# Set-up phase reworked: effective-filter matmuls start on half-loaded first-layer weights, with new DMA queues, semaphores, engine order and PSUM placement

A Trainium2 kernel in raw Bass, reviewed for correctness before it was run.

## The reference

~~~python
import numpy as np
import jax
import jax.numpy as jnp
def _softmax(x, axis=-1):
    return jax.nn.softmax(x, axis=axis)
def _gelu(x):
    return jax.nn.gelu(x, approximate=True)
def _silu(x):
    return jax.nn.silu(x)
def _sigmoid(x):
    return jax.nn.sigmoid(x)
def _layernorm(x, axis=-1, eps=1e-5):
    m = jnp.mean(x, axis=axis, keepdims=True)
    v = jnp.var(x, axis=axis, keepdims=True)
    return (x - m) / jnp.sqrt(v + eps)
def _scatter_add(tgt, idx, src, axis=0):
    return tgt.at[idx].add(src)
def _segment_sum(src, seg, n):
    return jax.ops.segment_sum(src, seg, n)
kernel_name = 'mk_conv_seq_d2_conv_nchw256_8c8d96'
def setup_inputs(seed: int = 0):
    np.random.seed(seed)
    _w = jnp.asarray
    def _rec_inputs():
        import jax
        import jax.numpy as jnp
        _gk = jax.random.key(seed)
        x = -0.0002928 + 1 * jax.random.normal(jax.random.fold_in(_gk, 1), (4, 256, 64, 64), jnp.float32)
        return x
    x = _rec_inputs()
    def _L0_conv_setup():
        import jax, jax.numpy as jnp
        import numpy as np
        from jax import lax
        B, C, H, W = (4, 256, 64, 64)
        DN = ('NCHW', 'OIHW', 'NCHW')
        key = jax.random.key(seed)
        k1, k2, k3, k4, k5 = jax.random.split(key, 5)
        x = jax.random.normal(k1, (B, C, H, W), dtype=jnp.float32)
        w1 = jax.random.normal(k2, (128, C, 7, 7), dtype=jnp.float32) * 0.02
        b1 = jax.random.normal(k3, (128,), dtype=jnp.float32) * 0.02
        w2 = jax.random.normal(k4, (49, 128, 1, 1), dtype=jnp.float32) * 0.02
        b2 = jax.random.normal(k5, (49,), dtype=jnp.float32) * 0.02
        return {'x': x, 'w1': w1, 'b1': b1, 'w2': w2, 'b2': b2}
    _L0_conv_all = _L0_conv_setup()
    _L0_conv_in = {k: v for k, v in _L0_conv_all.items() if k in ('w1', 'b1', 'w2', 'b2', )}
    del _L0_conv_all
    def _L1_conv_setup():
        import jax, jax.numpy as jnp
        import numpy as np
        EPS = 1e-05
        def _conv(x, w, stride=1, pad=0):
            return jax.lax.conv_general_dilated(x, w, window_strides=(stride, stride), padding=[(pad, pad), (pad, pad)], dimension_numbers=('NCHW', 'OIHW', 'NCHW'))
        def _bn_train(x, gamma, beta):
            mean = x.mean(axis=(0, 2, 3), keepdims=True)
            var = x.var(axis=(0, 2, 3), keepdims=True)
            xn = (x - mean) * jax.lax.rsqrt(var + EPS)
            return gamma[None, :, None, None] * xn + beta[None, :, None, None]
        key = jax.random.key(seed)
        ks = jax.random.split(key, 4)
        N, Cin, H, W = (32, 256, 56, 56)
        mid = 64
        return {'x': jax.random.normal(ks[0], (N, Cin, H, W), jnp.float32), 'w1': jax.random.normal(ks[1], (mid, Cin, 1, 1), jnp.float32), 'g1': jnp.ones((mid,), jnp.float32), 'b1': jnp.zeros((mid,), jnp.float32), 'w2': jax.random.normal(ks[2], (mid, mid, 3, 3), jnp.float32), 'g2': jnp.ones((mid,), jnp.float32), 'b2': jnp.zeros((mid,), jnp.float32), 'w3': jax.random.normal(ks[3], (4 * mid, mid, 1, 1), jnp.float32), 'g3': jnp.ones((4 * mid,), jnp.float32), 'b3': jnp.zeros((4 * mid,), jnp.float32)}
    _L1_conv_all = _L1_conv_setup()
    _L1_conv_in = {k: v for k, v in _L1_conv_all.items() if k in ('w1', 'g1', 'b1', 'w2', 'g2', 'b2', 'w3', 'g3', 'b3', )}
    del _L1_conv_all
    return {
        "x": x,
        "L0_conv_w1": _L0_conv_in["w1"],
        "L0_conv_b1": _L0_conv_in["b1"],
        "L0_conv_w2": _L0_conv_in["w2"],
        "L0_conv_b2": _L0_conv_in["b2"],
        "L1_conv_w1": _L1_conv_in["w1"],
        "L1_conv_g1": _L1_conv_in["g1"],
        "L1_conv_b1": _L1_conv_in["b1"],
        "L1_conv_w2": _L1_conv_in["w2"],
        "L1_conv_g2": _L1_conv_in["g2"],
        "L1_conv_b2": _L1_conv_in["b2"],
        "L1_conv_w3": _L1_conv_in["w3"],
        "L1_conv_g3": _L1_conv_in["g3"],
        "L1_conv_b3": _L1_conv_in["b3"],
    }
def reference(x, L0_conv_w1, L0_conv_b1, L0_conv_w2, L0_conv_b2, L1_conv_w1, L1_conv_g1, L1_conv_b1, L1_conv_w2, L1_conv_g2, L1_conv_b2, L1_conv_w3, L1_conv_g3, L1_conv_b3):
    import jax
    import jax.numpy as jnp
    def _L0_conv_ref(x, w1, b1, w2, b2):
        import jax, jax.numpy as jnp
        import numpy as np
        from jax import lax
        B, C, H, W = (4, 256, 64, 64)
        DN = ('NCHW', 'OIHW', 'NCHW')
        k = lax.conv_general_dilated(x, w1, window_strides=(1, 1), padding=[(6, 6), (6, 6)], rhs_dilation=(2, 2), dimension_numbers=DN) + b1[None, :, None, None]
        k = lax.conv_general_dilated(k, w2, window_strides=(1, 1), padding=[(0, 0), (0, 0)], dimension_numbers=DN) + b2[None, :, None, None]
        attn = jax.nn.softmax(k, axis=1)
        xp = jnp.pad(x, ((0, 0), (0, 0), (6, 6), (6, 6)))
        shifts = jnp.stack([xp[:, :, 2 * u:2 * u + x.shape[2], 2 * v:2 * v + x.shape[3]] for u in range(7) for v in range(7)], axis=1)
        return jnp.einsum('bkchw,bkhw->bchw', shifts, attn)
    def _L1_conv_ref(x, w1, g1, b1, w2, g2, b2, w3, g3, b3):
        import jax, jax.numpy as jnp
        import numpy as np
        EPS = 1e-05
        def _conv(x, w, stride=1, pad=0):
            return jax.lax.conv_general_dilated(x, w, window_strides=(stride, stride), padding=[(pad, pad), (pad, pad)], dimension_numbers=('NCHW', 'OIHW', 'NCHW'))
        def _bn_train(x, gamma, beta):
            mean = x.mean(axis=(0, 2, 3), keepdims=True)
            var = x.var(axis=(0, 2, 3), keepdims=True)
            xn = (x - mean) * jax.lax.rsqrt(var + EPS)
            return gamma[None, :, None, None] * xn + beta[None, :, None, None]
        residual = x
        h = jax.nn.relu(_bn_train(_conv(x, w1, 1, 0), g1, b1))
        h = jax.nn.relu(_bn_train(_conv(h, w2, 1, 1), g2, b2))
        h = _bn_train(_conv(h, w3, 1, 0), g3, b3)
        return jax.nn.relu(h + residual)
    def _gn(v, G=32, eps=1e-5):
        B_, C_, H_, W_ = v.shape
        g = v.reshape(B_, G, C_ // G, H_, W_)
        m = jnp.mean(g, axis=(2, 3, 4), keepdims=True)
        s = jnp.var(g, axis=(2, 3, 4), keepdims=True)
        return ((g - m) / jnp.sqrt(s + eps)).reshape(v.shape)
    def _ln_c(v, eps=1e-6):
        m = jnp.mean(v, axis=1, keepdims=True)
        s = jnp.var(v, axis=1, keepdims=True)
        return (v - m) / jnp.sqrt(s + eps)
    def _ln_t(v, eps=1e-5):
        m = jnp.mean(v, axis=-1, keepdims=True)
        s = jnp.var(v, axis=-1, keepdims=True)
        return (v - m) / jnp.sqrt(s + eps)
    def _to_tokens(v):
        B_, C_, H_, W_ = v.shape
        return v.reshape(B_, C_, H_ * W_).transpose(0, 2, 1)
    def _from_tokens(t, like):
        B_, C_, H_, W_ = like.shape
        return t.transpose(0, 2, 1).reshape(B_, C_, H_, W_)
    x = _L0_conv_ref(x, L0_conv_w1, L0_conv_b1, L0_conv_w2, L0_conv_b2)
    x = _L1_conv_ref(x, L1_conv_w1, L1_conv_g1, L1_conv_b1, L1_conv_w2, L1_conv_g2, L1_conv_b2, L1_conv_w3, L1_conv_g3, L1_conv_b3)
    return x
_drawn_inputs = setup_inputs
def setup_inputs(seed=0):
    import zlib
    import numpy as np
    out = dict(_drawn_inputs(seed))
    spreads = {'L1_conv_g1': (1.0, 0.2),
     'L1_conv_b1': (0.0, 0.1),
     'L1_conv_g2': (1.0, 0.2),
     'L1_conv_b2': (0.0, 0.1),
     'L1_conv_g3': (1.0, 0.2),
     'L1_conv_b3': (0.0, 0.1)}
    factors = {'L0_conv_b1': 8.0}
    for name, (base, spread) in spreads.items():
        noise = np.random.default_rng([zlib.crc32(name.encode()), seed]).standard_normal(out[name].shape)
        drawn = base * np.exp(spread * noise) if base else spread * noise
        out[name] = jnp.asarray(drawn.astype(out[name].dtype))
    for name, factor in factors.items():
        out[name] = (out[name] * factor).astype(out[name].dtype)
    return out
~~~

## The kernel before

This version passed the check below.

Parts that the change does not touch are left out, as marked.

~~~python
from contextlib import ExitStack
import numpy as np
import concourse.bass as bass
from concourse import mybir
F32 = mybir.dt.float32
F32R = mybir.dt.float32r
ALU = mybir.AluOpType
ACT = mybir.ActivationFunctionType
AX_X = mybir.AxisListType.X
P = 128
B, C, H, W = 4, 256, 64, 64
CB = C // P
K = 7
KK = K * K
KP = KK - 1
MID0 = 128
SH, SW = H // 2, W // 2
SPX = SH * SW
HALF = SPX // 2
HR = SH // 2
PAD = K // 2
NT = SH // 4
MID1 = 64
STEPS = 4 * B
EPS = 1e-5
PAIRS = 2 * B
XC = W + 2 * PAD + 2
XLEN = SH * XC + 6
NF = K * KP
BANK = 10 * KP
JN = SW // 4 + 1
SIG = 4 * JN * 16
TWO, ONE, MINUS, HALF1, MHALF, ZERO, INF = range(7)
TAPS = {TWO: (0, 1), ONE: (2, 3), MINUS: (4, 5), HALF1: (6, 7), MHALF: (8, 9), ZERO: (10, 11), INF: (12,)}
NW = 13
DIRECT = {0: 10, 3: 12, 4: 11}
PART, WHOLE = 0, 1
SUMS = {3: [(PART, 0, 4.0, 2, 0), (PART, 1, 4.0, 3, 1), (WHOLE, 0, 2.0, 1, 0),
# ... lines 39 to 43 left out
WHOLES = [t[1] for v in (3, 6) for t in SUMS[v] if t[0] == WHOLE]
MADE = {3: len(SUMS[3]), 6: len(SUMS[3]) + len(SUMS[6])}
WHOLE_AT = [n + 1 for n, t in enumerate(SUMS[3] + SUMS[6]) if t[0] == WHOLE]
ORDER = [(TWO, 0), (ONE, 0), (MINUS, 0), (TWO, 1), (ONE, 1), (MINUS, 1), (HALF1, 0), (MHALF, 0), (HALF1, 1), (MHALF, 1),
         (ZERO, 0), (INF, 0), (ZERO, 1), (INF, 1)]
BANKS = {TWO: 0, ONE: 1, MINUS: 2, HALF1: 1, MHALF: 2, ZERO: 0, INF: 1}
CHUNKS = len(ORDER)
NCHUNK = PAIRS * CHUNKS
RING = 5
XBUFS = 3
XT_SLOTS = 6
TBUFS = 2
SLOTS = CHUNKS // 2
LAG = 3
DRAIN = STEPS - LAG
PXB = 12 * SW
TSTRIDE = PXB + 4
PXSTRIDE = 2 * NT * TSTRIDE - 4
BANDS = P * (PXSTRIDE + 4)
WIN = 10
def window(h, t):
    return max(4 * t - PAD, HR * h), min(4 * t + 4 + PAD, HR * h + HR)
TILES = [[t for t in range(NT) if window(h, t)[0] < window(h, t)[1]] for h in range(2)]
UNITS = [(h, t) for h in range(2) for t in TILES[h]]
# ... lines 68 to 72 left out
BY_POOL = (ONE, MINUS)
# ... lines 74 to 77 left out
def build(nc, x, w1, b1, w2, b2, v1, g1, c1, v2, g2, c2, v3, g3, c3, out):
    bands = nc.dram_tensor("bands", (2 * BANDS,), F32, kind="Internal").ap()
    x1_dram = nc.dram_tensor("x1_dram", (STEPS, CB, P, SPX), F32, kind="Internal").ap()
    y1_dram = nc.dram_tensor("y1_dram", (STEPS, MID1, SPX), F32, kind="Internal").ap()
    top = ExitStack()
    with top:
        def sem(name):
            return top.enter_context(nc.semaphore(name))
        def sb(stack, name, shape, dt=F32):
            return stack.enter_context(nc.sbuf_tensor(name, shape, dt))
        ps = top.enter_context(nc.psum_tensor("ps", [P, 8, 512], F32))
        psR = [ps[:, 3, :], ps[:, 4, :]]
        psXT, psB, psU = ps[:, 5, :], ps[:, 6, :], ps[:, 7, :]
        psW = [ps[:, 3, :], ps[:, 4, :], ps[:, 7, :], ps[:, 6, :]]
        ident = sb(top, "ident", [P, P])
        gavg = sb(top, "gavg", [P, P])
        stats1 = sb(top, "stats1", [MID1, 2 * STEPS, 6])
        bn = sb(top, "bn", [P, 8])
        l0 = ExitStack()
        w_hi = sb(l0, "w_hi", [P, CB, NW, NF], F32R)
        w_lo = sb(l0, "w_lo", [P, CB, NW, NF], F32R)
        ring = sb(l0, "ring", [P, RING, 2, SIG], F32R)
        xbuf = sb(l0, "xbuf", [P, XBUFS, XLEN])
        l0e = ExitStack()
        gap = sb(l0e, "gap", [P, C])
# ... lines 103 to 181 left out
        h1s.close()
        h2_hi = sb(l1, "h2_hi", [P, 8, SPX], F32R)
        h2_lo = sb(l1, "h2_lo", [P, 8, SPX], F32R)
        x1in = sb(l1, "x1in", [P, 7, 4, SPX])
        hT = sb(l1, "hT", [P, 2, 4, 2 * P], F32R)
        l1.close()
        def x1_place(u):
            return y[:, 4:8, :] if u == 6 else x1in[:, (2, 3, 4, 5, 6, 1, None, 0)[u], :, :]
        def out_place(u):
            place = x1_place(u - 1) if u else y[:, 0:4, :]
            return place.rearrange("p i e -> p (i e)").rearrange("p (r c) -> p r c", c=W)
        zeroed, consts, masked = sem("zeroed"), sem("consts"), sem("masked")
        small_loaded, bn_loaded, w1_loaded = sem("small_loaded"), sem("bn_loaded"), [sem("w1_loaded0"), sem("w1_loaded1")]
        bands_zero, edge_done = sem("bands_zero"), sem("edge_done")
        prep_pe, prep_dve = sem("prep_pe"), sem("prep_dve")
        weff_done, whi_done, wf_done, wlo_done = sem("weff_done"), sem("whi_done"), sem("wf_done"), sem("wlo_done")
        v1_hi_done, v1_lo_done = sem("v1_hi_done"), sem("v1_lo_done")
        wmade, wsum_hi_done, wsum_lo_done = sem("wmade"), sem("wsum_hi_done"), sem("wsum_lo_done")
        x_loaded = [sem(f"x_loaded{i}") for i in range(XBUFS)]
        pads_done, a_done, b_done, c_done = sem("pads_done"), sem("a_done"), sem("b_done"), sem("c_done")
        sig_dve, sig_pool, sig_step = sem("sig_dve"), sem("sig_pool"), sem("sig_step")
        sig_hi_done, sig_lo_done, chunk_done = sem("sig_hi_done"), sem("sig_lo_done"), sem("chunk_done")
        comb_done, spilled, add_done = sem("comb_done"), sem("spilled"), sem("add_done")
        max_done, sub_done, exp_done = sem("max_done"), sem("sub_done"), sem("exp_done")
        norm_done, probs_done = sem("norm_done"), sem("probs_done")
# ... lines 207 to 237 left out
        def image_parts(q, part):
# ... lines 239 to 242 left out
            return (part,)
        def positions(flat, off, step):
            return bass.AP(tensor=flat.tensor, offset=flat.offset + off,
                           ap=[list(flat.ap[0]), [step, 4 * JN], [4 * JN * step, 8], [1, 2]])
# ... lines 247 to 250 left out
        def xflat(i):
            return xbuf[:, i % XBUFS, :]
        def made(eng, k):
            eng.wait_ge(sig_pool if chunk_of(k)[1] in BY_POOL else sig_dve, signals(k))
        def split(k, i):
            return packed(ring[:, k % RING, i, :])
# ... lines 257 to 267 left out
        def by_fours(tile):
            return tile.rearrange("p r (j f) -> p r j f", f=4)
        def wait_slot(eng, g, t):
            if g >= DRAIN:
                if g > DRAIN:
                    eng.wait_ge(unit_done, len(UNITS) * (g - 1) + last_unit(t) + 1)
                else:
                    eng.wait_ge(chunk_done, NCHUNK)
            elif t >= 4:
                eng.wait_ge(unit_done, len(UNITS) * g + last_unit(t - 4) + 1)
            elif g:
                eng.wait_ge(unit_done, len(UNITS) * (g - 1) + last_unit(t + 4) + 1)
        def band_at(g, t):
            if g >= DRAIN:
                return band2_hi[:, t, :, :], band2_lo[:, t, :, :]
            return band_hi[:, t % 4, :, :], band_lo[:, t % 4, :, :]
        def xT_pair(g, pt):
# ... lines 285 to 287 left out
            return xT_hi[:, at:at + 2, :], xT_lo[:, at:at + 2, :]
        def wait_xT(eng, g, pt):
            if g >= DRAIN:
                if g > DRAIN:
                    eng.wait_ge(unit_done, len(UNITS) * (g - 1) + last_unit(2 * pt + 1) + 1)
                else:
                    eng.wait_ge(chunk_done, NCHUNK)
                return
            before = NT * g + 2 * pt + 1 - XT_SLOTS
            if before >= 0:
                eng.wait_ge(unit_done, len(UNITS) * (before // NT) + last_unit(before % NT) + 1)
        def hT_bank(k):
            return ps[:, (0, 1, 4, 5)[k % 4], :]
# ... lines 301 to 354 left out
        def turn_bank(kind, g, i):
            return ps[:, turn_bank_at(kind, g, i), :]
        def take_bank(eng, kind, g, i):
            n = turn_of[kind, g, i]
            held = [t for t in turns[0:n] if t[3] == turns[n][3]]
            if held:
                before, gb, ib = held[-1][0:3]
                if before == "band":
                    eng.wait_ge(band_lo_done, NT * gb + ib + 1)
                elif before == "x":
                    eng.wait_ge(xT_lo_done, x_count(gb, ib))
                else:
                    eng.wait_ge(y1_done, 2 * gb + ib + 1)
            else:
                if g >= DRAIN - 1:
                    eng.wait_ge(comb_done, COMBOS * PAIRS)
            return turn_bank(kind, g, i)
        PIECES = [(0, 0, HR + 1), (1, 0, HR + 1), (0, HR + 1, SH), (1, HR + 1, SH)] + [(i, 0, SH) for i in range(2, 8)]
# ... lines 373 to 378 left out
            n, cb = u // 2, u % 2
            for h in range(2):
                sp.wait_ge(f_out, 4 * u + 2 * h + 2)
                sp.dma_start(out[n, cb * P:(cb + 1) * P, 32 * h:32 * h + 32, :],
                             out_place(u)[:, 32 * h:32 * h + 32, :]).then_inc(out_stored, 16)
        def v2_of(rows, ty):
            at = (ty % 2) * 3 * MID1
            return psR[ty // 2][rows, at:at + 3 * MID1].rearrange("p (t m) -> p t m", m=MID1)
        def v2_blocks(v):
            even, odd = slice(0, MID1), slice(MID1, P)
            return [(v[even, 0:3, even], 1), (v[even, 0:3, odd], 0), (v[even, 3:6, odd], 2),
                    (v[odd, 0:3, even], 0), (v[odd, 3:6, even], 2), (v[odd, 3:6, odd], 1)]
        @block.sync
        def _(sp):
            def load_x(i):
                if i >= 2 * PAIRS:
                    return
                n, a, cb = i // 4, (i // 2) % 2, i % 2
                if i >= XBUFS:
                    k = chunk_at((i - XBUFS) // 2, INF, (i - XBUFS) % 2)
                    sp.wait_ge(sig_dve, signals(k))
                src = x[n, cb * P:(cb + 1) * P].rearrange("p (r a) w -> p r a w", a=2)[:, :, a, :]
                sp.dma_start(xflat(i)[:, 0:SH * XC].rearrange("p (r c) -> p r c", c=XC)[:, :, 2 * PAD:2 * PAD + W], src
                             ).then_inc(x_loaded[i % XBUFS], 16)
            sp.dma_start(w2raw[:, :], w2.rearrange("k o a b -> k (o a b)")).then_inc(small_loaded, 16)
            sp.dma_start(v1raw[:, :], v1.rearrange("m c a b -> m (c a b)")).then_inc(small_loaded, 16)
            sp.dma_start(b1s[:, :], b1.rearrange("(p a) -> p a", a=1)).then_inc(small_loaded, 16)
            sp.dma_start(b2raw[:, :], b2.rearrange("(a k) -> a k", a=1)).then_inc(small_loaded, 16)
            for kb in range(CB):
                sp.dma_start(w1raw[:, kb, :, :].rearrange("p c t -> p (c t)"),
                             w1[:, kb * P:(kb + 1) * P, :, :].rearrange("o c u v -> o (c u v)")
                             ).then_inc(w1_loaded[kb], 16)
                if kb == 0:
                    for i in range(CB):
                        load_x(i)
            load_x(2)
            sp.wait_ge(zeroed, 1)
            zeros = wide.rearrange("p w r e -> p (w r e)")
            size = P * 16 * K * SW
            for at in range(0, 2 * BANDS, size):
                n = min(size, 2 * BANDS - at)
                sp.dma_start(bands[at:at + n].rearrange("(p e) -> p e", p=P), zeros[:, 0:n // P]).then_inc(bands_zero, 16)
            for g in range(2):
                for i, t in enumerate((g1, c1, g2, c2)):
                    sp.dma_start(bn[64 * g:64 * g + 64, i:i + 1], t.rearrange("(p a) -> p a", a=1)).then_inc(bn_loaded, 16)
            for i, t in enumerate((g3, c3)):
                for cb in range(CB):
                    sp.dma_start(bn[:, 4 + 2 * i + cb:5 + 2 * i + cb],
                                 t[cb * P:(cb + 1) * P].rearrange("(p a) -> p a", a=1)).then_inc(bn_loaded, 16)
            sp.wait_ge(bands_zero, 64)
            def load_xq(g, pt):
# ... lines 430 to 446 left out
            def spill(s, first):
# ... lines 448 to 450 left out
                cols = slice(1, 3) if first == 1 else slice(0, 4, 3)
                sp.dma_start(up[0:P - 2, cols, :], logit[2:P, cols, 0:3 * KP]).then_inc(spilled, 16)
                sp.dma_start(dn[2:P, cols, :], logit[0:P - 2, cols, BANK - 3 * KP:BANK]).then_inc(spilled, 16)
            def scatter(s, b):
                sp.wait_ge(probs_done, s + 1)
# ... lines 456 to 557 left out
            load_x1(5)
            sp.wait_ge(hT_ps, 16)
            sp.wait_ge(h2_lo_done, 8)
            load_x1(6)
            sp.wait_ge(sums_ps, 1)
            sp.wait_ge(bn_dve, BN3_READ)
            load_x1(7)
            for u in range(8):
                store_out(sp, u)
            sp.wait_ge(out_stored, 16 * 16)
        @block.gpsimd
        def _(pool):
            for t in (ident[:, :], gavg[:, :], up[:, :, :], dn[:, :, :], smx[:, :, :]):
                pool.memset(t, 0.0).then_inc(consts, 1)
            for t in (ones[:, :], inside[:, :, :]):
                pool.memset(t, 1.0).then_inc(consts, 1)
            pool.memset(bias[:, :], 0.0).then_inc(consts, 1)
            for c0, c1 in ((0, 2 * PAD), (2 * PAD + W, XC)):
                pool.memset(xbuf[:, :, 0:SH * XC].rearrange("p i (r c) -> p i r c", c=XC)[:, :, :, c0:c1], 0.0).then_inc(consts, 1)
            pool.memset(xbuf[:, :, SH * XC:XLEN], 0.0).then_inc(consts, 1)
            pool.wait_ge(consts, 11)
            puts = [(ident[:, :], 1.0, 0), (gavg[:, :], 0.5, 0), (gavg[:, :], 0.5, 64), (gavg[:, :], 0.5, -64)]
            for i, (t, value, off) in enumerate(puts):
                if i:
                    pool.wait_ge(masked, i)
                pool.affine_select(out=t, in_=t, compare_op=ALU.not_equal, fill=value, base=off, pattern=[[-1, P]],
                                   channel_multiplier=1).then_inc(masked, 1)
            pool.wait_ge(masked, len(puts))
            pool.memset(wide[:, :, :, :], 0.0).then_inc(zeroed, 1)
            def signal(k):
                s, point, cb = chunk_of(k)
                if point not in BY_POOL:
                    return
                pool.wait_ge(b_done, 2 * s + cb + 1)
                if k >= TBUFS:
                    pool.wait_ge(sig_lo_done, k - TBUFS + 1)
                two = pairs2.rearrange("p (m t b) -> p m t b", t=2, b=2)
                pool.tensor_tensor(whole[:, k % TBUFS, :].rearrange("p (m b) -> p m b", b=2), two[:, :, 1, :], two[:, :, 0, :],
                                   ALU.add if point == ONE else ALU.subtract).then_inc(sig_pool, 1)
            def sig_lo(k):
# ... lines 598 to 642 left out
            pool.wait_ge(corners, 4)
            pool.wait_ge(unit_done, len(UNITS) * STEPS)
            pool.wait_ge(y_done, 2 * STEPS)
            done = 0
# ... lines 647 to 658 left out
                    pool.memset(t[:, :, :, :, e:e + 1].bitcast(F32), 0.0).then_inc(borders, 1)
                done += 2
            pool.wait_ge(vt_done, 2)
            pool.memset(cov[:, :], 0.0).then_inc(cov_zero, 1)
            for i in range(8):
                pool.wait_ge(centered, 2 * i + 2)
                pool.tensor_tensor(h2_lo[:, i, :], y[:, i, :], h2_hi[:, i, :].bitcast(F32), ALU.subtract
                                   ).then_inc(h2_lo_done, 1)
        @block.scalar
        def _(act):
            def copy(dst, src):
                return act.activation(dst, src, ACT.Copy)
            act.wait_ge(prep_pe, 3)
            for kb in range(CB):
                copy(v1pack[:, kb, 0:MID1], psXT[:, kb * MID1:(kb + 1) * MID1]).then_inc(v1_hi_done, 1)
            act.wait_ge(consts, 11)
            def sig_hi(k):
                made(act, k)
                if k >= RING:
                    act.wait_ge(chunk_done, k - RING + 1)
                copy(split(k, 0), positions(whole[:, k % TBUFS, :], 0, 2)).then_inc(sig_hi_done, 1)
            def whole_hi(i):
                cb, j = divmod(i, len(WHOLES))
                act.wait_ge(wmade, MADE[6] * cb + WHOLE_AT[j])
                copy(w_hi[:, cb, WHOLES[j], :], wsum[:, i % 3, :]).then_inc(wsum_hi_done, 1)
            for i in range(CB * K):
                cb, v = divmod(i, K)
                act.wait_ge(weff_done, i + 1)
                if v in DIRECT:
                    copy(w_hi[:, cb, DIRECT[v], :], psW[i % 4][:, 0:NF]).then_inc(whi_done, 1)
                if cb:
                    act.wait_ge(wmade, MADE[3] if v <= 3 else MADE[6])
                copy(wf[:, v, :], psW[i % 4][:, 0:NF]).then_inc(wf_done, 1)
                if 1 <= i <= RING - 3:
                    sig_hi(i - 1)
# ... lines 694 to 703 left out
            def x_hi(g, h):
                act.wait_ge(unit_done, len(UNITS) * g + (5 if h == 0 else 10))
                if before_half(g, h):
                    act.wait_ge(y_done, before_half(g, h))
# ... lines 708 to 727 left out
            def bandhi(g, t):
                act.wait_ge(bt_done, NT * g + t + 1)
                wait_slot(act, g, t)
                lo, hi = band_cols(t)
                copy(by_fours(band_at(g, t)[0][:, band_rows(t), :]), window_of(turn_bank("band", g, t)[:, lo:hi])).then_inc(band_hi_done, 1)
            def yhalf(g, h):
                act.wait_ge(y_done, 2 * g + h + 1)
# ... lines 735 to 739 left out
            def exponentials(s):
                act.wait_ge(sub_done, s + 1)
                act.activation(probs[:, :, :, 0], smx[:, 1, :].rearrange("p (w r) -> p w r", r=4), ACT.Exp, scale=-1.0).then_inc(exp_done, 1)
                act.activation(probs[:, :, :, 1:KK], probs[:, :, :, 1:KK], ACT.Exp).then_inc(exp_done, 1)
            def image_part(image, part):
                if part in (0, 2, 4):
# ... lines 746 to 822 left out
            act.wait_ge(y_loaded, 16 * (STEPS - LAG))
            act.wait_ge(unit_done, len(UNITS) * STEPS)
            for n, (i, r0, r1) in enumerate(PIECES):
                if i == 6:
# ... lines 827 to 831 left out
                for a in range(2):
                    copy(h1_part(h1_hi, i, a, r0, r1), y_part(i, a, r0, r1)).then_inc(h1_hi_done, 1)
            act.wait_ge(h1_lo_done, 2 * len(PIECES))
            for n, k in enumerate(C2_ORDER):
                act.wait_ge(c2_done, n + 1)
                copy(y[:, k // 2, (k % 2) * HALF:(k % 2 + 1) * HALF], ps[:, k % 8, :]).then_inc(c2_copied, 1)
            def hT_hi(k):
                act.wait_ge(hT_ps, k + 1)
# ... lines 840 to 863 left out
                for k in range(4):
                    h, a = divmod(k, 2)
                    act.wait_ge(f_added, 4 * u + k + 1)
                    act.activation(out_place(u)[:, 32 * h + a:32 * h + 32:2, :].rearrange("p r (c b) -> p b r c", b=2),
                                   x1_place(u)[:, 2 * a:2 * a + 2, h * HALF:(h + 1) * HALF].rearrange("p b (r c) -> p b r c", c=SW),
                                   ACT.Relu, bias=shift[:, 2 + cb:3 + cb]).then_inc(f_out, 1)
        @block.tensor
        def _(pe):
            def mm3(dst, l_hi, l_lo, r_hi_, r_lo_, first, last, **kw):
                pe.matmul(dst, l_hi, r_hi_, start=first, stop=False, **kw)
                pe.matmul(dst, l_hi, r_lo_, start=False, stop=False, **kw)
                return pe.matmul(dst, l_lo, r_hi_, start=False, stop=last, **kw)
            pe.wait_ge(masked, 4)
            pe.wait_ge(small_loaded, 64)
            pe.transpose(psU[:, 0:KK], w2raw[:, :], ident[0:KK, 0:KK]).then_inc(prep_pe, 1)
            for kb in range(CB):
                pe.transpose(psXT[:, kb * MID1:(kb + 1) * MID1], v1raw[:, kb * P:(kb + 1) * P],
                             ident[0:MID1, 0:MID1]).then_inc(prep_pe, 1)
            pe.wait_ge(prep_dve, 3)
            pe.matmul(psB[:, 0:KP], b1bc[:, :], w2T[:, :], start=True, stop=False)
            pe.matmul(psB[:, 0:KP], ones[:, :], b2row[:, :], start=False, stop=True).then_inc(prep_pe, 1)
            for i in range(CB * K):
                kb, v = divmod(i, K)
                if v == 0:
                    pe.wait_ge(w1_loaded[kb], 16)
                if i == 3:
                    pe.wait_ge(prep_dve, 4)
                if i >= 4:
                    pe.wait_ge(wf_done, i - 3)
                    if (i - 4) % K in DIRECT:
                        pe.wait_ge(wlo_done, len(DIRECT) * ((i - 4) // K) + sorted(DIRECT).index((i - 4) % K) + 1)
                for p in range(K):
                    mm = pe.matmul(psW[i % 4][:, p * KP:(p + 1) * KP], w1raw[:, kb, :, (K - 1 - p) * K + v], w2T[:, :],
                                   start=True, stop=True)
                mm.then_inc(weff_done, 1)
            def conv_part(k, part):
                s, point, cb = chunk_of(k)
                taps = TAPS[point]
                if part == 0:
                    if k in (0, 3):
                        pe.wait_ge(wlo_done, len(DIRECT) * (cb + 1))
                        pe.wait_ge(wsum_hi_done, len(WHOLES) * (cb + 1))
                        pe.wait_ge(wsum_lo_done, len(WHOLES) * (cb + 1))
                    pe.wait_ge(sig_lo_done, k + 1)
                    if cb == 0:
                        if point in (TWO, ONE, MINUS):
                            if s:
# ... lines 911 to 921 left out
                if part == 1:
                    mm.then_inc(chunk_done, 1)
            def band_T(g, t):
                if g == STEPS - 1:
# ... lines 926 to 931 left out
                for i in range(3):
                    tile = t - 1 + i
                    if 0 <= tile < NT:
                        src = raw_of(g, tile)[:, (2 - i) * P:(3 - i) * P]
                        mm = pe.transpose(bank[:, i * P:(i + 1) * P], src, ident[:, :])
                mm.then_inc(bt_done, 1)
            def x_T(g, pt):
                if g > DRAIN:
# ... lines 940 to 947 left out
                for t in range(2):
                    for kb in range(CB):
                        mm = pe.transpose(bank[:, t * C + kb * P:t * C + (kb + 1) * P],
                                          src[:, kb, 4 * t:4 * t + 4, g % 2::2], ident[:, :])
                mm.then_inc(xt_done, 1)
            def unit(g, i):
                h, t = UNITS[i]
# ... lines 955 to 965 left out
                for cb in range(CB):
                    cols = slice(cb * P, (cb + 1) * P)
                    mm = mm3(psX(g, h)[cb][:, (lo - HR * h) * SW:(hi - HR * h) * SW],
                             xs[0][:, t % 2, cols], xs[1][:, t % 2, cols], bands_of[0][:, win, :], bands_of[1][:, win, :],
                             first, t == TILES[h][-1], skip_group_check=True)
                mm.then_inc(unit_done, 1)
            def proj(g, h):
                bank = take_bank(pe, "proj", g, h)
                for cb in range(CB):
                    pe.wait_ge(x1_hi_done, 4 * g + 2 * h + cb + 1)
                    pe.wait_ge(x1_lo_done, 4 * g + 2 * h + cb + 1)
                    for j, r in enumerate(x1_of(g, h)[1:3]):
                        mm = pe.matmul(bank, v1pack[:, cb, :], r[:, cb, :],
                                       start=(cb == 0 and j == 0), stop=(cb == CB - 1 and j == 1))
                mm.then_inc(y_done, 1)
            def image_part(image, part):
                if part in (0, 2, 4):
# ... lines 983 to 1039 left out
            def prepare():
# ... lines 1041 to 1043 left out
                for k in range(2):
# ... lines 1045 to 1047 left out
                    if k == 1:
                        for cb in range(CB):
                            mm = pe.transpose(psR[1][:, C + cb * P:C + (cb + 1) * P], v3raw[:, cb, :, :], ident[:, :])
                    mm.then_inc(vt_done, 1)
            for q in range(2 * PAIRS):
                half(q)
# ... lines 1054 to 1057 left out
            def average(k, col):
                pe.wait_ge(bn_dve, k)
                pe.matmul(ps[:, 7, 0:1], gavg[:, :], mv[:, col:col + 1], start=True, stop=True).then_inc(bn_pe, 1)
            pe.wait_ge(bn_dve, BN1_STAT)
            pe.matmul(ps[:, 7, 0:2], gavg[0:MID1, :], mv[0:MID1, 0:2], start=True, stop=True).then_inc(bn_pe, 1)
            pe.wait_ge(band_lo_done, NT * STEPS)
            spare = [b for b in (turn_bank_at("band", STEPS - 1, t) for t in (NT - 1, NT - 2)) if b != 7][0]
# ... lines 1065 to 1070 left out
            for k in C2_ORDER:
# ... lines 1072 to 1075 left out
                for i, t in enumerate(taps):
# ... lines 1077 to 1083 left out
                    mm = mm3(ps[:, k % 8, :], v2_hi[:, t, :], v2_lo[:, t, :],
                             h1_hi[:, src[0], src[1], src[2], src[3]], h1_lo[:, src[0], src[1], src[2], src[3]],
                             i == 0, i == 5)
                mm.then_inc(c2_done, 1)
            def warm(count):
                for i in range(count):
# ... lines 1090 to 1095 left out
            def hT_of(k):
# ... lines 1097 to 1100 left out
                for t in range(4):
                    at = h * HALF + t * P
                    mm = pe.transpose(hT_bank(k)[:, t * P:(t + 1) * P], y[:, i, at:at + P], ident[:, :])
                mm.then_inc(hT_ps, 1)
            def gram(k):
                pe.wait_ge(hT_hi_done, k + 1)
                pe.wait_ge(hT_lo_done, k + 1)
                for t in range(4):
                    mm = pe.matmul(ps[:, 2, 0:2 * P], hT[:, k % 2, t, 0:P], hT[:, k % 2, t, :], start=(k, t) == (0, 0), stop=(k, t) == (15, 3))
                mm.then_inc(gram_done, 1)
            for k in range(16):
                hT_of(k)
# ... lines 1113 to 1116 left out
            def last(m):
# ... lines 1118 to 1123 left out
                for b in range(2):
# ... lines 1125 to 1127 left out
                    mm = mm3(f_banks(m)[:, b, :], v3_hi[:, a, cb * P:(cb + 1) * P], v3_lo[:, a, cb * P:(cb + 1) * P],
                             h2_hi[:, sub, h * HALF:(h + 1) * HALF], h2_lo[:, sub, h * HALF:(h + 1) * HALF], True, True)
                mm.then_inc(f_done, 1)
            last(0)
            pe.wait_ge(bn_dve, BN3_COV)
            pe.wait_ge(vT_done, 2)
            pe.matmul(ps[:, 3, 0:C], cov[:, :], vT[:, :], start=True, stop=True).then_inc(quad_ps, 1)
            last(1)
            pe.wait_ge(bn_dve, BN3_QUAD)
            for cb in range(CB):
                pe.matmul(ps[:, 3, C + 2 * cb:C + 2 * cb + 2], vT[:, cb * P:(cb + 1) * P], gm[:, 0:2], start=True, stop=True)
                mm = pe.matmul(ps[:, 3, C + 4 + cb:C + 5 + cb], quad[:, cb * P:(cb + 1) * P], gm[:, 15:16], start=True, stop=True)
            mm.then_inc(sums_ps, 1)
            for m in range(2, 32):
                last(m)
        @block.vector
        def _(dve):
            def minus(dst, a, b):
                return dve.tensor_tensor(dst, a, b, ALU.subtract)
            dve.wait_ge(consts, 11)
            dve.wait_ge(masked, 4)
            for i, cols in enumerate((ident[:, 14::16], ident[:, 0::16], ident[:, 0:16], ident[:, P - 16:P],
                                      ident[:, 15::16], ident[:, 1::16])):
                dve.tensor_reduce(edge[:, i:i + 1], cols, AX_X, ALU.add).then_inc(edge_done, 1)
            dve.wait_ge(edge_done, 6)
            dve.tensor_tensor(edge[:, 0:2], edge[:, 0:2], edge[:, 4:6], ALU.add).then_inc(edge_done, 1)
            dve.wait_ge(edge_done, 7)
            dve.tensor_scalar(edge[:, 0:4], edge[:, 0:4], -1.0, 1.0, ALU.mult, ALU.add).then_inc(edge_done, 1)
            dve.wait_ge(edge_done, 8)
            for f in range(4):
                if f < PAD:
                    dve.tensor_copy(inside[:, f, 0:PAD - f], edge[:, 2:3].to_broadcast([P, PAD - f])).then_inc(edge_done, 1)
                if f:
                    dve.tensor_copy(inside[:, f, K - f:K], edge[:, 3:4].to_broadcast([P, f])).then_inc(edge_done, 1)
            dve.wait_ge(edge_done, 14)
            dve.wait_ge(small_loaded, 64)
            dve.tensor_copy(b1bc[:, :], b1s[:, 0:1].to_broadcast([P, P])).then_inc(prep_dve, 1)
            dve.wait_ge(prep_pe, 1)
            minus(b2row[:, :], b2raw[:, 1:KK], b2raw[:, 0:1].to_broadcast([1, KP])).then_inc(prep_dve, 1)
            dve.tensor_copy(edge[:, 6:7], psU[:, 0:1]).then_inc(edge_done, 1)
            dve.wait_ge(edge_done, 15)
            minus(w2T[:, :], psU[:, 1:KK], edge[:, 6:7].to_broadcast([P, KP])).then_inc(prep_dve, 1)
            dve.wait_ge(v1_hi_done, 2)
            for kb in range(CB):
                minus(v1pack[:, kb, MID1:P], psXT[:, kb * MID1:(kb + 1) * MID1],
                      v1pack[:, kb, 0:MID1].bitcast(F32)).then_inc(v1_lo_done, 1)
            dve.wait_ge(prep_pe, 4)
            dve.tensor_copy(bias[:, 3 * KP:7 * KP].rearrange("p (r k) -> p r k", k=KP),
                            psB[:, 0:KP].unsqueeze(1).to_broadcast([P, 4, KP])).then_inc(prep_dve, 1)
            counted = [0]
            def filter_op(out, factor, a, b):
                if counted[0]:
                    dve.wait_ge(wmade, counted[0])
                dve.scalar_tensor_tensor(out=out, in0=a, scalar=factor, in1=b, op0=ALU.mult, op1=ALU.add).then_inc(wmade, 1)
                counted[0] += 1
            def direct_lo(cb, v):
                w, i = DIRECT[v], K * cb + v
                dve.wait_ge(whi_done, len(DIRECT) * cb + sorted(DIRECT).index(v) + 1)
                dve.wait_ge(wf_done, i + 1)
                minus(w_lo[:, cb, w, :], psW[i % 4][:, 0:NF], w_hi[:, cb, w, :].bitcast(F32)).then_inc(wlo_done, 1)
            def filter_lo(i):
                cb, j = divmod(i, len(WHOLES))
                w = WHOLES[j]
                dve.wait_ge(wsum_hi_done, i + 1)
                minus(w_lo[:, cb, w, :], wsum[:, i % 3, :], w_hi[:, cb, w, :].bitcast(F32)).then_inc(wsum_lo_done, 1)
            def filters(cb, v):
                dve.wait_ge(wf_done, K * cb + v + 1)
# ... lines 1195 to 1286 left out
            def softmax_top(s):
# ... lines 1288 to 1298 left out
                m = smx[:, 1, :].rearrange("p (w r) -> p w r", r=4)
                dve.tensor_reduce(smx[:, 0, :].rearrange("p (w r) -> p w r", r=4), lg, AX_X, ALU.max).then_inc(max_done, 1)
                dve.wait_ge(max_done, 2 * s + 1)
                dve.tensor_reduce(smx[:, 1, :], both, AX_X, ALU.max).then_inc(max_done, 1)
                dve.wait_ge(max_done, 2 * s + 2)
                minus(probs[:, :, :, 1:KK], lg, m.unsqueeze(3).to_broadcast([P, 4, 4, KP])).then_inc(sub_done, 1)
            def softmax_end(s):
                dve.wait_ge(exp_done, 2 * s + 2)
                m = smx[:, 0:2, :].rearrange("p i (w r) -> p i w r", r=4)
                dve.tensor_reduce(m[:, 0], probs[:, :, :, :], AX_X, ALU.add).then_inc(norm_done, 1)
                dve.wait_ge(norm_done, 3 * s + 1)
                dve.reciprocal(smx[:, 1, :], smx[:, 0, :]).then_inc(norm_done, 1)
                dve.wait_ge(norm_done, 3 * s + 2)
                part = me[:, 0:16 * K].rearrange("p (w r v) -> p w r v", r=4, v=K)
                dve.tensor_tensor(part, m[:, 1].unsqueeze(3).to_broadcast([P, 4, 4, K]),
                                  inside[:, :, :].unsqueeze(2).to_broadcast([P, 4, 4, K]), ALU.mult).then_inc(norm_done, 1)
                dve.wait_ge(norm_done, 3 * s + 3)
                if s:
# ... lines 1317 to 1322 left out
            def x_lo(g, h):
                for cb in range(CB):
                    dve.wait_ge(x1_hi_done if late(g, h) else x1_done, 4 * g + 2 * h + cb + 1)
                    if cb == 0 and before_half(g, h):
                        dve.wait_ge(y_done, before_half(g, h))
                    minus(x1_of(g, h)[2][:, cb, :], psX(g, h)[cb], x1_of(g, h)[1][:, cb, :].bitcast(F32)).then_inc(x1_lo_done, 1)
            def xT(g, pt):
                dve.wait_ge(xT_hi_done, x_count(g, pt))
                wait_xT(dve, g, pt)
                hi, lo = xT_pair(g, pt)
                minus(lo, turn_bank("x", g, pt).rearrange("p (t c) -> p t c", c=C), hi.bitcast(F32)).then_inc(xT_lo_done, 1)
            def bandlo(g, t):
                dve.wait_ge(band_hi_done, NT * g + t + 1)
# ... lines 1336 to 1411 left out
            def prepare(a):
# ... lines 1413 to 1415 left out
                for k in range(3 * a, 3 * a + 3):
                    (lo, ty), (hi, _) = v2_blocks(v2_lo)[k], v2_blocks(v2_hi)[k]
                    minus(lo, v2_of(rows, ty), hi.bitcast(F32)).then_inc(v_lo_done, 1)
                minus(v3_lo[rows, a, :], psR[1][rows, C:2 * C], v3_hi[rows, a, :].bitcast(F32)).then_inc(v_lo_done, 1)
            for q in range(2 * PAIRS):
                half(q)
# ... lines 1422 to 1446 left out
            def norm(i, pes):
# ... lines 1448 to 1455 left out
                affine(i, 1, mv[:, 5:6].to_broadcast([P, 2]), mv[:, 2:3], bn[:, 2 * i:2 * i + 1],
                       bn[:, 2 * i + 1:2 * i + 2], i + 1)
            dve.wait_ge(bn_loaded, 16 * 12)
            dve.tensor_scalar(gm[:, 2:3], bn[:, 3:4], 0.0, None, ALU.max).then_inc(center_done, 1)
            dve.memset(gm[:, 15:16], 1.0 / (B * H * W)).then_inc(center_done, 1)
# ... lines 1461 to 1521 left out
_INS = ["x", "L0_conv_w1", "L0_conv_b1", "L0_conv_w2", "L0_conv_b2", "L1_conv_w1", "L1_conv_g1", "L1_conv_b1",
        "L1_conv_w2", "L1_conv_g2", "L1_conv_b2", "L1_conv_w3", "L1_conv_g3", "L1_conv_b3"]
def kernel(**inputs):
# ... lines 1525 to 1528 left out
    for name in _INS:
        a = np.ascontiguousarray(inputs[name])
        arrays[f"in_{name}"] = a
        args.append(nc.dram_tensor(f"in_{name}", a.shape, mybir.dt.from_np(a.dtype), kind="ExternalInput").ap())
    args.append(nc.dram_tensor("out_0", (B, C, H, W), F32, kind="ExternalOutput").ap())
# ... lines 1534 to 1537 left out
~~~

## The change

The change shortens the start of the kernel by letting TensorE begin the effective-filter products as soon as `w2` and half of the first `w1` block have arrived. The `w1` load is cut into three parts, two of them issued from the Activation queue. The identity matrix is built first, `w2T` moves to the head of the VectorE program, and the first four products are computed in two halves of 64 output partitions. The bias product moves out of bank 6 into bank 5 beside the `v1` transposes, so that all four `psW` banks are free for the early products.

~~~diff
--- before.py
+++ after.py
@@ -86,9 +86,9 @@
         def sb(stack, name, shape, dt=F32):
             return stack.enter_context(nc.sbuf_tensor(name, shape, dt))
         ps = top.enter_context(nc.psum_tensor("ps", [P, 8, 512], F32))
         psR = [ps[:, 3, :], ps[:, 4, :]]
-        psXT, psB, psU = ps[:, 5, :], ps[:, 6, :], ps[:, 7, :]
+        psXT, psB, psU = ps[:, 5, 0:P], ps[:, 5, C:C + KP], ps[:, 7, :]
         psW = [ps[:, 3, :], ps[:, 4, :], ps[:, 7, :], ps[:, 6, :]]
         ident = sb(top, "ident", [P, P])
         gavg = sb(top, "gavg", [P, P])
         stats1 = sb(top, "stats1", [MID1, 2 * STEPS, 6])
@@ -190,9 +190,10 @@
         def out_place(u):
             place = x1_place(u - 1) if u else y[:, 0:4, :]
             return place.rearrange("p i e -> p (i e)").rearrange("p (r c) -> p r c", c=W)
         zeroed, consts, masked = sem("zeroed"), sem("consts"), sem("masked")
-        small_loaded, bn_loaded, w1_loaded = sem("small_loaded"), sem("bn_loaded"), [sem("w1_loaded0"), sem("w1_loaded1")]
+        small_loaded, bn_loaded, w1_loaded = sem("small_loaded"), sem("bn_loaded"), [sem(f"w1_loaded{i}") for i in range(3)]
+        w2_loaded = sem("w2_loaded")
         bands_zero, edge_done = sem("bands_zero"), sem("edge_done")
         prep_pe, prep_dve = sem("prep_pe"), sem("prep_dve")
         weff_done, whi_done, wf_done, wlo_done = sem("weff_done"), sem("whi_done"), sem("wf_done"), sem("wlo_done")
         v1_hi_done, v1_lo_done = sem("v1_hi_done"), sem("v1_lo_done")
@@ -387,8 +388,14 @@
         def v2_blocks(v):
             even, odd = slice(0, MID1), slice(MID1, P)
             return [(v[even, 0:3, even], 1), (v[even, 0:3, odd], 0), (v[even, 3:6, odd], 2),
                     (v[odd, 0:3, even], 0), (v[odd, 3:6, even], 2), (v[odd, 3:6, odd], 1)]
+        W1_PARTS = [(0, 0, MID0 // 2), (0, MID0 // 2, MID0), (1, 0, MID0)]
+        def load_w1(eng, i):
+            kb, lo, hi = W1_PARTS[i]
+            eng.dma_start(w1raw[:, kb, lo:hi, :].rearrange("p c t -> p (c t)"),
+                          w1[:, kb * P + lo:kb * P + hi, :, :].rearrange("o c u v -> o (c u v)")
+                          ).then_inc(w1_loaded[i], 16)
         @block.sync
         def _(sp):
             def load_x(i):
                 if i >= 2 * PAIRS:
@@ -399,19 +406,16 @@
                     sp.wait_ge(sig_dve, signals(k))
                 src = x[n, cb * P:(cb + 1) * P].rearrange("p (r a) w -> p r a w", a=2)[:, :, a, :]
                 sp.dma_start(xflat(i)[:, 0:SH * XC].rearrange("p (r c) -> p r c", c=XC)[:, :, 2 * PAD:2 * PAD + W], src
                              ).then_inc(x_loaded[i % XBUFS], 16)
-            sp.dma_start(w2raw[:, :], w2.rearrange("k o a b -> k (o a b)")).then_inc(small_loaded, 16)
+            sp.dma_start(w2raw[:, :], w2.rearrange("k o a b -> k (o a b)")).then_inc(w2_loaded, 16)
             sp.dma_start(v1raw[:, :], v1.rearrange("m c a b -> m (c a b)")).then_inc(small_loaded, 16)
             sp.dma_start(b1s[:, :], b1.rearrange("(p a) -> p a", a=1)).then_inc(small_loaded, 16)
             sp.dma_start(b2raw[:, :], b2.rearrange("(a k) -> a k", a=1)).then_inc(small_loaded, 16)
-            for kb in range(CB):
-                sp.dma_start(w1raw[:, kb, :, :].rearrange("p c t -> p (c t)"),
-                             w1[:, kb * P:(kb + 1) * P, :, :].rearrange("o c u v -> o (c u v)")
-                             ).then_inc(w1_loaded[kb], 16)
-                if kb == 0:
-                    for i in range(CB):
-                        load_x(i)
+            sp.wait_ge(w1_loaded[0], 16)
+            for i in range(CB):
+                load_x(i)
+            load_w1(sp, 2)
             load_x(2)
             sp.wait_ge(zeroed, 1)
             zeros = wide.rearrange("p w r e -> p (w r e)")
             size = P * 16 * K * SW
@@ -566,24 +570,27 @@
                 store_out(sp, u)
             sp.wait_ge(out_stored, 16 * 16)
         @block.gpsimd
         def _(pool):
-            for t in (ident[:, :], gavg[:, :], up[:, :, :], dn[:, :, :], smx[:, :, :]):
+            def diagonal(t, value, off):
+                pool.affine_select(out=t, in_=t, compare_op=ALU.not_equal, fill=value, base=off, pattern=[[-1, P]],
+                                   channel_multiplier=1).then_inc(masked, 1)
+            pool.memset(ident[:, :], 0.0).then_inc(consts, 1)
+            pool.wait_ge(consts, 1)
+            diagonal(ident[:, :], 1.0, 0)
+            for t in (gavg[:, :], up[:, :, :], dn[:, :, :], smx[:, :, :]):
                 pool.memset(t, 0.0).then_inc(consts, 1)
             for t in (ones[:, :], inside[:, :, :]):
                 pool.memset(t, 1.0).then_inc(consts, 1)
             pool.memset(bias[:, :], 0.0).then_inc(consts, 1)
             for c0, c1 in ((0, 2 * PAD), (2 * PAD + W, XC)):
                 pool.memset(xbuf[:, :, 0:SH * XC].rearrange("p i (r c) -> p i r c", c=XC)[:, :, :, c0:c1], 0.0).then_inc(consts, 1)
             pool.memset(xbuf[:, :, SH * XC:XLEN], 0.0).then_inc(consts, 1)
             pool.wait_ge(consts, 11)
-            puts = [(ident[:, :], 1.0, 0), (gavg[:, :], 0.5, 0), (gavg[:, :], 0.5, 64), (gavg[:, :], 0.5, -64)]
-            for i, (t, value, off) in enumerate(puts):
-                if i:
-                    pool.wait_ge(masked, i)
-                pool.affine_select(out=t, in_=t, compare_op=ALU.not_equal, fill=value, base=off, pattern=[[-1, P]],
-                                   channel_multiplier=1).then_inc(masked, 1)
-            pool.wait_ge(masked, len(puts))
+            for i, off in enumerate((0, 64, -64)):
+                pool.wait_ge(masked, i + 1)
+                diagonal(gavg[:, :], 0.5, off)
+            pool.wait_ge(masked, 4)
             pool.memset(wide[:, :, :, :], 0.0).then_inc(zeroed, 1)
             def signal(k):
                 s, point, cb = chunk_of(k)
                 if point not in BY_POOL:
@@ -667,8 +674,10 @@
         @block.scalar
         def _(act):
             def copy(dst, src):
                 return act.activation(dst, src, ACT.Copy)
+            for i in range(2):
+                load_w1(act, i)
             act.wait_ge(prep_pe, 3)
             for kb in range(CB):
                 copy(v1pack[:, kb, 0:MID1], psXT[:, kb * MID1:(kb + 1) * MID1]).then_inc(v1_hi_done, 1)
             act.wait_ge(consts, 11)
@@ -872,31 +881,41 @@
             def mm3(dst, l_hi, l_lo, r_hi_, r_lo_, first, last, **kw):
                 pe.matmul(dst, l_hi, r_hi_, start=first, stop=False, **kw)
                 pe.matmul(dst, l_hi, r_lo_, start=False, stop=False, **kw)
                 return pe.matmul(dst, l_lo, r_hi_, start=False, stop=last, **kw)
-            pe.wait_ge(masked, 4)
-            pe.wait_ge(small_loaded, 64)
+            def weff(i, lo, hi):
+                kb, v = divmod(i, K)
+                for p in range(K):
+                    mm = pe.matmul(psW[i % 4][lo:hi, p * KP:(p + 1) * KP], w1raw[:, kb, lo:hi, (K - 1 - p) * K + v], w2T[:, :],
+                                   start=True, stop=True)
+                return mm
+            pe.wait_ge(masked, 1)
+            pe.wait_ge(w2_loaded, 16)
             pe.transpose(psU[:, 0:KK], w2raw[:, :], ident[0:KK, 0:KK]).then_inc(prep_pe, 1)
+            pe.wait_ge(prep_dve, 1)
+            pe.wait_ge(w1_loaded[0], 16)
+            for i in range(4):
+                weff(i, 0, P // 2)
+            pe.wait_ge(small_loaded, 48)
             for kb in range(CB):
                 pe.transpose(psXT[:, kb * MID1:(kb + 1) * MID1], v1raw[:, kb * P:(kb + 1) * P],
                              ident[0:MID1, 0:MID1]).then_inc(prep_pe, 1)
             pe.wait_ge(prep_dve, 3)
-            pe.matmul(psB[:, 0:KP], b1bc[:, :], w2T[:, :], start=True, stop=False)
-            pe.matmul(psB[:, 0:KP], ones[:, :], b2row[:, :], start=False, stop=True).then_inc(prep_pe, 1)
-            for i in range(CB * K):
+            pe.matmul(psB, b1bc[:, :], w2T[:, :], start=True, stop=False)
+            pe.matmul(psB, ones[:, :], b2row[:, :], start=False, stop=True).then_inc(prep_pe, 1)
+            pe.wait_ge(w1_loaded[1], 16)
+            for i in range(4):
+                weff(i, P // 2, P).then_inc(weff_done, 1)
+            pe.wait_ge(prep_dve, 4)
+            for i in range(4, CB * K):
                 kb, v = divmod(i, K)
-                if v == 0:
-                    pe.wait_ge(w1_loaded[kb], 16)
-                if i == 3:
-                    pe.wait_ge(prep_dve, 4)
+                if i == K:
+                    pe.wait_ge(w1_loaded[2], 16)
                 if i >= 4:
                     pe.wait_ge(wf_done, i - 3)
                     if (i - 4) % K in DIRECT:
                         pe.wait_ge(wlo_done, len(DIRECT) * ((i - 4) // K) + sorted(DIRECT).index((i - 4) % K) + 1)
-                for p in range(K):
-                    mm = pe.matmul(psW[i % 4][:, p * KP:(p + 1) * KP], w1raw[:, kb, :, (K - 1 - p) * K + v], w2T[:, :],
-                                   start=True, stop=True)
-                mm.then_inc(weff_done, 1)
+                weff(i, 0, P).then_inc(weff_done, 1)
             def conv_part(k, part):
                 s, point, cb = chunk_of(k)
                 taps = TAPS[point]
                 if part == 0:
@@ -1143,38 +1162,37 @@
         @block.vector
         def _(dve):
             def minus(dst, a, b):
                 return dve.tensor_tensor(dst, a, b, ALU.subtract)
+            dve.wait_ge(prep_pe, 1)
+            dve.tensor_copy(edge[:, 6:7], psU[:, 0:1]).then_inc(edge_done, 1)
+            dve.wait_ge(edge_done, 1)
+            minus(w2T[:, :], psU[:, 1:KK], edge[:, 6:7].to_broadcast([P, KP])).then_inc(prep_dve, 1)
             dve.wait_ge(consts, 11)
-            dve.wait_ge(masked, 4)
+            dve.wait_ge(small_loaded, 48)
+            dve.tensor_copy(b1bc[:, :], b1s[:, 0:1].to_broadcast([P, P])).then_inc(prep_dve, 1)
+            minus(b2row[:, :], b2raw[:, 1:KK], b2raw[:, 0:1].to_broadcast([1, KP])).then_inc(prep_dve, 1)
             for i, cols in enumerate((ident[:, 14::16], ident[:, 0::16], ident[:, 0:16], ident[:, P - 16:P],
                                       ident[:, 15::16], ident[:, 1::16])):
                 dve.tensor_reduce(edge[:, i:i + 1], cols, AX_X, ALU.add).then_inc(edge_done, 1)
-            dve.wait_ge(edge_done, 6)
+            dve.wait_ge(edge_done, 7)
             dve.tensor_tensor(edge[:, 0:2], edge[:, 0:2], edge[:, 4:6], ALU.add).then_inc(edge_done, 1)
-            dve.wait_ge(edge_done, 7)
+            dve.wait_ge(edge_done, 8)
             dve.tensor_scalar(edge[:, 0:4], edge[:, 0:4], -1.0, 1.0, ALU.mult, ALU.add).then_inc(edge_done, 1)
-            dve.wait_ge(edge_done, 8)
+            dve.wait_ge(edge_done, 9)
             for f in range(4):
                 if f < PAD:
                     dve.tensor_copy(inside[:, f, 0:PAD - f], edge[:, 2:3].to_broadcast([P, PAD - f])).then_inc(edge_done, 1)
                 if f:
                     dve.tensor_copy(inside[:, f, K - f:K], edge[:, 3:4].to_broadcast([P, f])).then_inc(edge_done, 1)
-            dve.wait_ge(edge_done, 14)
-            dve.wait_ge(small_loaded, 64)
-            dve.tensor_copy(b1bc[:, :], b1s[:, 0:1].to_broadcast([P, P])).then_inc(prep_dve, 1)
-            dve.wait_ge(prep_pe, 1)
-            minus(b2row[:, :], b2raw[:, 1:KK], b2raw[:, 0:1].to_broadcast([1, KP])).then_inc(prep_dve, 1)
-            dve.tensor_copy(edge[:, 6:7], psU[:, 0:1]).then_inc(edge_done, 1)
             dve.wait_ge(edge_done, 15)
-            minus(w2T[:, :], psU[:, 1:KK], edge[:, 6:7].to_broadcast([P, KP])).then_inc(prep_dve, 1)
             dve.wait_ge(v1_hi_done, 2)
             for kb in range(CB):
                 minus(v1pack[:, kb, MID1:P], psXT[:, kb * MID1:(kb + 1) * MID1],
                       v1pack[:, kb, 0:MID1].bitcast(F32)).then_inc(v1_lo_done, 1)
             dve.wait_ge(prep_pe, 4)
             dve.tensor_copy(bias[:, 3 * KP:7 * KP].rearrange("p (r k) -> p r k", k=KP),
-                            psB[:, 0:KP].unsqueeze(1).to_broadcast([P, 4, KP])).then_inc(prep_dve, 1)
+                            psB.unsqueeze(1).to_broadcast([P, 4, KP])).then_inc(prep_dve, 1)
             counted = [0]
             def filter_op(out, factor, a, b):
                 if counted[0]:
                     dve.wait_ge(wmade, counted[0])
~~~

## The check

The check is the build for the chip, then a run in the instruction-level simulator with its race detector on. The run must end, and the outputs must be finite and agree with the reference within bounds. The ways it can end:

A. it passes
B. a data race: two accesses to the same memory (SBUF, PSUM or DRAM) that nothing orders, a PSUM bank conflict among them
C. a semaphore race: a wait that different increments can meet, or an increment or clear that is not ordered with a wait and can change what the wait sees
D. deadlock or hang: instructions wait on each other for ever, whether the build finds the cycle, the simulator stops, or the run times out
E. NaN or inf turns up in an output or on the way
F. wrong values: finite, but they differ from the reference by more than the check allows
G. a read of memory that was never written or still holds another tile's data, or an access out of bounds
H. the build refuses the kernel: no space, an operand or instruction that the hardware rules do not allow, or a check of the builder such as low-precision accumulation
I. the chip stops the program with an error

## The review, before the run

**Pool set-up.** `consts` still totals 11: 1 for `ident`, 4 zeros, 2 ones, 1 bias, 2 border memsets and 1 tail. `pool.wait_ge(consts, 1)` can be met only by the `ident` memset. `masked` reaches 1 for `ident`, then 2 to 4 in a waited chain on `gavg`. PE now waits only for `masked` 1. Its late use of `gavg` is still ordered, because every `sig_lo_done` it waits for comes from Pool after `pool.wait_ge(masked, 4)`. Safe.

**Loads.** `small_loaded` now has three DMAs, and both visible waits ask for 48. `w2_loaded` and the three `w1_loaded` semaphores carry one DMA each. `W1_PARTS` covers channels 0:64 and 64:128 of block 0 and all of block 1. PE waits for part 0 before the low halves, part 1 before the high halves and part 2 at `i == K`. SP's wait for `w1_loaded[0]` depends only on ACT's first, unconditional DMA. Safe.

**DVE counts.** `edge_done` is 1 for column 6, 7 after six reductions, then 8, 9, and 15 after the six `inside` copies. Each wait matches. `ident` reaches DVE through `masked` 1, the PE transpose and `prep_pe` 1. `prep_dve` is 1 for `w2T`, 2 and 3 for `b1bc` and `b2row`, 4 for the bias. PE's read of `ones` is covered, since `prep_dve` 3 follows DVE's `consts` 11.

**Deadlock.** DVE needs `prep_pe` 1, which needs only `masked` 1 and `w2_loaded`. PE's wait for `prep_dve` 4 needs `v1_hi_done` 2 and `prep_pe` 4, both reachable without later PE work. No cycle.

**Banks 3, 4, 6, 7.** `psU` shares bank 7 with `psW[2]`. Both DVE reads of `psU` finish before `prep_dve` 1, which PE awaits before any `weff`. Bank 6 no longer holds `psB`, so the early `weff(3, …)` is free. The low halves carry no increment, but `weff_done` sits on later matmuls of the same in-order engine. Outputs at partitions 0:64 and 64:128 are quadrant-aligned, each product is its own start/stop group, and 336 columns fit a bank.

**Bank 5: least trust.** The line is `psXT, psB, psU = ps[:, 5, 0:P], ps[:, 5, C:C + KP], ps[:, 7, :]`. `psXT` takes columns 0:128 and `psB` columns 256:304 of one bank, both on all 128 partitions. The addresses are disjoint; the bank and quadrants are not.

After the second `v1` transpose (`prep_pe` 3), ACT is released to run `copy(v1pack[:, kb, 0:MID1], psXT[...])` twice. DVE then reads `psXT` again after `v1_hi_done` 2. Meanwhile PE passes `pe.wait_ge(prep_dve, 3)` and issues `pe.matmul(psB, b1bc[:, :], w2T[:, :], …)` and its partner into bank 5.

The third `prep_dve` increment is `b2row`. It depends on `prep_pe` 1, `consts` and `small_loaded`, and not on `v1_hi_done` or `v1_lo_done`. So neither ACT's nor DVE's reads of bank 5 are ordered before PE's writes. `prep_dve` 4 would order them, but it is awaited only after the `psB` product.

The overlap is likely in time too. `prep_dve` 3 should be set while PE waits for 1.6 MB of `w1` and runs 28 products. PE then goes straight from the transposes into the `psB` product, just as ACT wakes.

The Trainium skill's PSUM page says a TensorE write and a ScalarE or VectorE access to one bank and quadrant at once is a collision, even at disjoint columns. The old code gave `psB` bank 6, apart from `psXT` in bank 5, so this exposure is new. A wait for `v1_lo_done` 2 before the `psB` product would close it. The remaining doubt is whether the detector works by bank or by address.

**Numerics.** The products and sums are unchanged.

Chances: A 24%, B 65%, C 2%, D 2%, E 1%, F 1%, G 1%, H 3%, I 1%.

Forecast: B

## The result

The version failed with a data race.

~~~text
PsumBankConflict: PSUM bank conflict (core 0): Activation READ(ps) and the earlier PE WRITE(ps) both use PSUM bank 5, partitions 0-31, and nothing orders them: the earlier instruction is PE instruction #32 and engine Activation is only synchronized with PE instructions through #31. Two engines may not access one 2048-byte PSUM bank within the same 32-partition quadrant at the same time, reads included and whether or not their bytes overlap (here partitions 0-127 on PE and 0-127 on Activation): the bank is one single-ported RAM per partition and the hardware does not arbitrate. On trn2 the NEFF runs to completion and NRT reports TRAINIUM_NC_ERROR_TYPE_PSUM_COLLISION (NRT_EXEC_COMPLETED_WITH_ERR, code 1004), a colliding read can return corrupted data and a colliding Activation or DVE write is mostly dropped; measured for every pairing of a PE write, an Activation read or write and a DVE read or write in one block, clean across quadrants and across banks. Order the two with a semaphore wait, or put them on different banks. (neuron-cc's scheduler fences such pairs, in a pass concourse does not run; Tile serializes the accesses to each PSUM bank.)
Prior Instruction I-2838 :  PE Matmult wait:S[prep_dve]>=3 out=[dt.float32@ps_set+2816:[[4096, 128], [1, 48]]] in=[dt.float32@w2T_set:[[48, 128], [1, 48]], dt.float32@b1bc_set:[[128, 128], [1, 128]]] start_tensor_calc=True stop_tensor_calc=False tile_size=(128, 128) tile_position=(0, 0) 
Current Instruction I-1173 : ACT Activation wait:S[prep_pe]>=3 out=[dt.float32r@v1pack_set:[[256, 128], [1, 64]]] in=[dt.float32@ps_set+2560:[[4096, 128], [1, 64]], 0, 1, 0] func=ActivationFunctionType.Copy  update:S[v1_hi_done]++1
~~~

## The repair

A later version passed the same check. Against the failing version:

~~~diff
--- before.py
+++ after.py
@@ -81,19 +81,19 @@
     y1_dram = nc.dram_tensor("y1_dram", (STEPS, MID1, SPX), F32, kind="Internal").ap()
     top = ExitStack()
     with top:
         def sem(name):
             return top.enter_context(nc.semaphore(name))
         def sb(stack, name, shape, dt=F32):
             return stack.enter_context(nc.sbuf_tensor(name, shape, dt))
         ps = top.enter_context(nc.psum_tensor("ps", [P, 8, 512], F32))
         psR = [ps[:, 3, :], ps[:, 4, :]]
-        psXT, psB, psU = ps[:, 5, 0:P], ps[:, 5, C:C + KP], ps[:, 7, :]
+        psXT, psB, psU = ps[:, 5, 0:P], ps[:, 0, 0:KP], ps[:, 7, :]
         psW = [ps[:, 3, :], ps[:, 4, :], ps[:, 7, :], ps[:, 6, :]]
         ident = sb(top, "ident", [P, P])
         gavg = sb(top, "gavg", [P, P])
         stats1 = sb(top, "stats1", [MID1, 2 * STEPS, 6])
         bn = sb(top, "bn", [P, 8])
         l0 = ExitStack()
         w_hi = sb(l0, "w_hi", [P, CB, NW, NF], F32R)
         w_lo = sb(l0, "w_lo", [P, CB, NW, NF], F32R)
         ring = sb(l0, "ring", [P, RING, 2, SIG], F32R)
~~~

## Why

**The fault.** The change puts two short-lived set-up results into one PSUM bank:

`psXT, psB, psU = ps[:, 5, 0:P], ps[:, 5, C:C + KP], ps[:, 7, :]`

Before it, `psB` was bank 6 and `psXT` was bank 5. Now `psXT` has columns 0 to 127 of bank 5 and `psB` has columns 256 to 303, both on all 128 partitions. No byte is shared, but the bank and all four quadrants are.

**The addresses in the message.** A bank is 512 fp32 columns, so bank 5 starts at element 5 × 512 = 2560. The Activation read is at `ps_set+2560`, 64 columns wide, which is the `v1pack` copy of `psXT` for `kb` = 0. The PE write is at `ps_set+2816`, which is 2560 + 256, and is 48 columns wide. That is the first `psB` product, with `w2T` and `b1bc` as operands.

**The instruction numbers.** PE first issues 1 transpose into `psU`, then 4 × 7 = 28 low-half products, then 2 `v1` transposes. That makes 31. The second `v1` transpose raises `prep_pe` to 3, which is what ACT waits for, so ACT is ordered after PE through #31. The `psB` product is #32. This matches "only synchronized with PE instructions through #31".

**Why nothing orders them.** PE starts #32 after `pe.wait_ge(prep_dve, 3)`. The three increments are `w2T`, `b1bc` and `b2row`. VectorE reaches all three without waiting for `v1_hi_done` or `v1_lo_done`. The first wait that would cover the reads of `psXT` is for `prep_dve` 4, and PE takes it only after the `psB` pair and the high-half products.

In this run the product came first and the ACT copy was recorded against it. By the code, VectorE's subtraction, which also reads `psXT`, is equally unordered against the `psB` pair. The message names only the ACT read.

**The repair.** One expression changes: `psB` becomes `ps[:, 0, 0:KP]`. Bank 5 then holds only the two transposes in this phase, and both readers already wait for those, ACT through `prep_pe` 3 and VectorE through `v1_hi_done` 2. The conflicting pair no longer shares a bank, so this is a cure and does not merely silence the detector.

Bank 0 is free at that point. `psW` uses banks 3, 4, 6 and 7, and `psU` uses 7. The convolution uses bank 0 later through `BANKS`, but PE passes `pe.wait_ge(prep_dve, 4)` before it. VectorE raises that count on its `bias` copy, which reads `psB`.

An alternative is to keep bank 5 and make PE wait for `v1_lo_done` 2 before the `psB` product. It is not run, and it could hold PE back.

**What has nothing to do with it.** The split `w1` loads, the new semaphores, the reordered Pool and VectorE programs and the half-height products all remain in the passing version.

**What is not settled.** The run was in the simulator and stopped at the first conflict, so it does not show how long the two accesses would overlap on hardware.

## On a chip

By the Trainium skill's PSUM page, a TensorE write and a ScalarE read that meet in one bank and quadrant raise a collision error on trn2 even at disjoint columns. The run ends with status 1004 and the colliding read can return wrong values, here into `v1pack`. The harm occurs only if the two accesses overlap in time, which no run above shows on hardware, though the code leaves them free to do so.

## The review in hindsight

The forecast was right and named the line, the two accesses and the missing order. What decided it was working out what `prep_dve` 3 stands for: "It depends on `prep_pe` 1, `consts` and `small_loaded`, and not on `v1_hi_done` or `v1_lo_done`." That shows the PE wait says nothing about the readers of `psXT`. The review also checked bank and quadrant separately from addresses, so the disjoint columns did not settle the matter.

Its stated doubt was "whether the detector works by bank or by address", with 24% left on a pass. The PSUM page it cites makes this a hardware rule by bank and quadrant, so a check for it had every reason to go by bank.

The suggested wait for `v1_lo_done` 2 differs from the repair that was made, which moved `psB` to bank 0, unused at that point. Both address the same cause; only the move was run.

## What to carry to other kernels

When a change moves a PSUM result into a bank that already holds another, treat the bank and its 32-partition quadrants as the shared resource, even when the columns are disjoint. For each pair of engines on that bank, find the wait that orders their accesses, reads included (here the new write after the last read of the old tenant), and list which instructions raise the awaited count. A wait that covers only the operands of a matmul does not protect the neighbours of its output.
